# A change to a kernel

A Trainium2 kernel in raw Bass. Each change is traced through the code before it is run; then its result is given, and at the end why.

## The inputs

The reference program's inputs, by name, type and shape:

~~~text
x: float32 [8, 512, 512]
ctx_768: float32 [8, 512, 384]
L0_xattn_Wv: float32 [256, 512]
L0_xattn_bv: float32 [256]
L0_xattn_Wt: float32 [256, 384]
L0_xattn_bt: float32 [256]
L0_ffn_w1: float32 [2048, 512]
L0_ffn_conv_w: float32 [2048, 1, 3]
L0_ffn_conv_b: float32 [2048]
L0_ffn_w2: float32 [512, 2048]
L1_xattn_w_q: float32 [512, 512]
L1_xattn_b_q: float32 [512]
L1_xattn_w_k: float32 [384, 512]
L1_xattn_b_k: float32 [512]
L1_xattn_w_v: float32 [384, 512]
L1_xattn_b_v: float32 [512]
L1_xattn_w_o: float32 [512, 512]
L1_xattn_b_o: float32 [512]
L1_ffn_W_r: float32 [512, 512]
L1_ffn_W_k: float32 [512, 512]
L1_ffn_W_v: float32 [512, 512]
L1_ffn_mu_r: float32 [512]
L1_ffn_mu_k: float32 [512]
~~~

## The kernel

This version passes the check below. Parts that the changes do not touch are left out, as marked.

~~~python
from contextlib import ExitStack
import numpy as np
import concourse.bass as bass
from concourse import mybir
F32 = mybir.dt.float32
F16 = mybir.dt.float16
BF16 = mybir.dt.bfloat16
ALU = mybir.AluOpType
ACT = mybir.ActivationFunctionType
AX = mybir.AxisListType
P = 128
B, S, D = 8, 512, 512
DC, H0, F = 384, 256, 2048
NH, DH = 16, 32
TT = S // P
KD, KC, KH, KF = D // P, DC // P, H0 // P, F // P
# ... lines 17 to 20 left out
WS = 64.0
MROW = 3 * DH
MS = 64.0
class Tally:
    def __init__(self, sem, per, by=1, credited=None):
        self.sem, self.per, self.by = sem, per, by
# ... lines 27 to 30 left out
    def wait(self, eng, b, k):
        n = self.count(b, k)
        if isinstance(n, int) and n <= 1:
            return
        eng.wait_ge(self.sem, n)
        if not isinstance(n, int) and eng.engine in (mybir.EngineType.Pool, mybir.EngineType.DVE, mybir.EngineType.SP):
            eng.nop(nofuse=True)
def program(nc, x_d, ctx_d, wv_d, bv_d, wt_d, bt_d, w1_d, cw_d, cb_d, w2_d,
            wq_d, bq_d, wk_d, bk_d, wvv_d, bvv_d, wo_d, bo_d, wr_d, wkk_d, wvo_d, mur_d, muk_d, out_d):
    with ExitStack() as ctx:
        X = ctx.enter_context(nc.sbuf_tensor("X", [P, B * TT * D], F32))
        ident = ctx.enter_context(nc.sbuf_tensor("ident", [P, P], F32))
        ones = ctx.enter_context(nc.sbuf_tensor("ones", [P, P], F32))
        mhalf = ctx.enter_context(nc.sbuf_tensor("mhalf", [P, TT], F32))
        banks = [ctx.enter_context(nc.psum_tensor(f"bank{i}", [P, 512], F32)) for i in range(8)]
        def tile(b, q):
# ... lines 47 to 63 stand in the diff
        def _(e):
            for t in tallies:
                e.sem_inc(t.sem, 1 + (t.per * t.by if t in done else 0))
def norm_tools(env, a, sem, tally, load=None, parts=False):
    nc, X, tile = env["nc"], env["X"], env["tile"]
    st, mv, ve, rstd, z = a["st"], a["mv"], a["ve"], a["rstd"], a["z"]
    s_st, s_mv, s_ve, s_rstd, s_z, s_T = (tally(n, per) for n, per in
                                          (("st", TT), ("mv", TT), ("ve", 1), ("rstd", 1), ("z", TT), ("T", KD)))
    def stats(e, b, q):
        if load is not None and q == 0:
            load.wait(e, b, 1)
        e.bn_stats(st[:, q, :], tile(b, q)).then_inc(s_st.sem, 1)
    def moments(e, b):
        for q in range(TT):
            s_st.wait(e, b, q + 1)
            e.bn_aggr(mv[:, q, :], st[:, q, :]).then_inc(s_mv.sem, 1)
    def normalise(e, b, tiles=range(TT)):
        if 0 in tiles:
            s_rstd.wait(e, b, 1)
            s_T.wait(e, b, 0)
        for q in tiles:
            e.tensor_scalar(z[:, q, :], tile(b, q), mv[:, q, 0:1], rstd[:, q:q + 1],
                            ALU.subtract, ALU.mult).then_inc(s_z.sem, 1)
# ... lines 87 to 97 left out
    def chunk(e, b, c, bank, src=None):
        for q in range(TT):
            last = e.transpose(bank[:, q * P:(q + 1) * P], (src or z)[:, q, c * P:(c + 1) * P], env["ident"][:, :])
        last.then_inc(s_T.sem, 1)
# ... lines 102 to 128 left out
def cosine_attention(env, x_d, ctx_d, wv_d, bv_d, wt_d, bt_d, raw, w1_d, w2_d):
    nc, X, tile, banks, ident, ones = (env[k] for k in ("nc", "X", "tile", "banks", "ident", "ones"))
    with ExitStack() as ctx:
# ... lines 132 to 145 stand in the diff
        z, mv, rstd = a["z"], a["mv"], a["rstd"]
        T, PB, NT, NV, DB = banks[0:2] + banks[6:8], banks[2:4], banks[4], banks[5], banks[6:8] + banks[2:4]
        credited = []
        tally = lambda n, per, by=1: Tally(sem(n), per, by, credited)
        s_x, s_cf = tally("x", 1, 16), tally("cf", 1, 16)
        s_hi, s_lo, s_bias, s_const, s_ws = (sem(n) for n in ("hi", "lo", "bias", "const", "ws"))
        s_raw, s_next = [sem(f"raw{i}") for i in range(2)], [sem(f"next{i}") for i in range(2)]
        s_zh, s_zl = tally("zh", KD), tally("zl", KD)
        s_ch, s_cl = tally("ch", 1), tally("cl", 1)
# ... lines 155 to 160 left out
        stats, moments, normalise, ln_p, chunk, ln_t, s_T, s_z, s_rstd = norm_tools(env, a, sem, tally, s_x, parts=True)
        stage = pf[:, :, :].rearrange("p m s -> p (m s)")
        ws, wa, wvec = load_split([
            (wv_d.rearrange("(c p) n -> p c n", p=P), stage[:, 0:KD * H0], wvh[:, :], wvl[:, :]),
            (wt_d.rearrange("(c p) n -> p c n", p=P), stage[:, KD * H0:(KD + KC) * H0], wth[:, :], wtl[:, :])],
            s_raw, s_hi, s_lo)
# ... lines 167 to 196 left out
            def context(b):
                s_ch.wait(e, b, 1)
                e.tensor_tensor(cl[:, :, :], cf[:, :, :], ch[:, :, :], ALU.subtract).then_inc(s_cl.sem, 1)
# ... lines 200 to 217 left out
            def step(b, last):
                split(b, 0)
                split(b, 1)
                if not last:
                    ln_p(e, b + 1)
                    centre(b + 1)
                split(b, 2)
                split(b, 3)
                if not last:
                    context(b + 1)
                add(b)
# ... lines 229 to 231 left out
            def high(b, c):
                s_proj.wait(e, b, 0)
                s_T.wait(e, b, c + 1)
                e.activation(zh[:, c, :], T[c][:, :], ACT.Copy).then_inc(s_zh.sem, 1)
# ... lines 236 to 253 left out
            def context(b):
                s_cf.wait(e, b, 1)
                s_proj.wait(e, b, KH - 2 * KH)
                e.activation(ch[:, :, :], cf[:, :, :], ACT.Copy).then_inc(s_ch.sem, 1)
# ... lines 258 to 291 left out
            def low(b, c):
                s_zh.wait(e, b, c + 1)
                e.tensor_tensor(zl[:, c, :], T[c][:, :], zh[:, c, :], ALU.subtract).then_inc(s_zl.sem, 1)
# ... lines 295 to 342 left out
        def _(e):
# ... lines 344 to 386 left out
            def transposed(b, c, prev=None):
                if c == 0:
                    s_z.wait(e, b, TT)
                if prev is not None and c < 2:
                    s_zl.wait(e, prev, c + 1)
                if prev is not None and c >= 2:
                    s_y.wait(e, prev, c - 1)
                chunk(e, b, c, T[c])
# ... lines 395 to 397 left out
            def step(b, last):
                for i in range(2 * KH):
                    project(b, i)
                norms_t(b)
                norms_v(b, (0, 1))
                dots(b, 0)
                norms_v(b, (2, 3))
                for q in range(1, TT):
                    dots(b, q)
                if not last:
# ... lines 408 to 422 stand in the diff
        NG, NQ = 8, 8
        pairs = w1raw[:, :].rearrange("p (j s i) -> p j s i", s=S, i=2)
# ... lines 425 to 439 stand in the diff
        SECOND = (15, 16, 16, 17, 18, 18, 19, 20, 20, 21, 21, 22, 23, 23, 24, 25)
        BY_ACT = (1, 2, 5, 8, 10, 11, 12, 14)
        GROUPS = ((0, NG), (NG, 14), (14, KF))
# ... lines 443 to 449 stand in the diff
        HB, AB, OB = banks[0:3], banks[3], banks[4:8]
        NHB = len(HB)
        s_wd, s_ws, s_wp, s_wm, s_wt, s_wq, s_c = (sem(n) for n in ("wd", "ws", "wp", "wm", "wt", "wq", "c"))
        s_zh, s_zl = tally("zh", KD), tally("zl", KD)
        s_am, s_r1, s_r2 = tally("am", 3), tally("r1", TT), tally("r2", TT)
        s_h, s_y, s_c1, s_g = (tally(n, KF) for n in ("h", "y", "c1", "g"))
        s_t, s_c3, s_pk = tally("t", KF), tally("c3", KF), tally("pk", 2 * len(GROUPS) - 1)
        s_aT, s_am2, s_rs2, s_bc, s_s2b = (tally(n, k) for n, k in
                                                 (("aT", 1), ("am2", 3), ("rs2", 1), ("bc", 1), ("s2b", 1)))
        s_u, s_gq = tally("u", KF), tally("gq", KF - len(BY_ACT))
# ... lines 460 to 466 stand in the diff
        nact = lambda r: sum(i < r for i in BY_ACT)
        hb = lambda odd, j: HB[(j + odd) % NHB][:, :]
        first_bank = lambda c: banks[3 - c % 2]
# ... lines 470 to 483 left out
        def steps(e, step):
            step(0, 0, False, False, True, True)
            step(1, 1, True, False, True, True)
# ... lines 487 to 494 stand in the diff
        def _(e):
# ... lines 496 to 501 stand in the diff
            e.memset(round_c[:, :], ROUND).then_inc(s_c, 1)
            e.memset(shift[:, :], RAISE).then_inc(s_c, 1)
            e.memset(nshift[:, :], -SHIFT).then_inc(s_c, 1)
            def scaled(b, odd, r):
# ... lines 506 to 508 left out
                e.tensor_tensor(o, o, s2b[:, :], ALU.mult).then_inc(s_u.sem, 1)
# ... lines 510 to 523 stand in the diff
                            scaled(b - 2, odd, r)
                    if has_a:
# ... lines 526 to 538 left out
            s_s2b.wait(e, B - 1, 1)
# ... lines 540 to 545 stand in the diff
                s_h.wait(e, b - 1, 0)
                s_T.wait(e, b, c + 1)
                e.activation(zh(odd, c), bank[:, :], ACT.Copy).then_inc(s_zh.sem, 1)
# ... lines 549 to 555 stand in the diff
                e.activation(t[:, (j + odd) % NTP, 0:S - 1], hb(odd, j)[:, 1:S], ACT.Copy,
                             scale=cwm[:, 3 * j + 2:3 * j + 3]).then_inc(s_t.sem, 1)
            def silu(b, odd, j, reused):
                s_c3.wait(e, b, j + 1)
                if reused:
                    if j < NG:
# ... lines 562 to 568 stand in the diff
                e.activation(gq[:, r % NQ, :], g(odd, ORDER[r]), ACT.Identity, bias=shift[:, 0:1]).then_inc(s_ga.sem, 1)
# ... lines 570 to 578 left out
            def spread_out(b):
                s_u.wait(e, b, 0)
                s_bc.wait(e, b, 1)
                e.activation(s2b[:, :], AB[:, :], ACT.Copy).then_inc(s_s2b.sem, 1)
            def settled(n, i):
                e.wait_ge(s_wt, 2 * (KD * n + i + 1))
                r, q = ((w1raw, w1q), (w2raw, w2q))[n]
# ... lines 586 to 592 stand in the diff
                        mine += [(b - 2, odd, r) for r in in_step(lambda r: act_step(r) - KF, j) if on_act(r)]
                    if has_a:
# ... lines 595 to 609 left out
                    if has_a and not has_c and j == 1:
                        e.wait_ge(s_ws, 2)
                        e.activation(w2sum[:, :], AB[:, :], ACT.Copy).then_inc(s_wq, 1)
                    if ahead2 and j >= 12:
                        normalised(b + 2, j - 12)
                    late_by = 0 if has_a else 2
# ... lines 616 to 622 stand in the diff
            e.activation(ident16[:, :], ident[:, :], ACT.Copy).then_inc(s_c, 1)
# ... lines 624 to 636 left out
            e.wait_ge(s_wq, 1)
            steps(e, step)
            silu(B - 1, 1, KF - 2, True)
            silu(B - 1, 1, KF - 1, True)
# ... lines 641 to 648 stand in the diff
        @block.vector
        def _(e):
# ... lines 651 to 681 left out
            def low(b, odd, c, bank):
                s_zh.wait(e, b, c + 1)
                e.tensor_tensor(zl(odd, c), bank[:, :], zh(odd, c), ALU.subtract).then_inc(s_zl.sem, 1)
# ... lines 685 to 687 left out
                e.tensor_scalar(gq[:, r % NQ, :], g(odd, ORDER[r]), RAISE, None, ALU.add).then_inc(s_gq.sem, 1)
# ... lines 689 to 695 stand in the diff
                lo, hi = GROUPS[k]
                s_g.wait(e, b, hi)
                if k == 0:
                    s_aT.wait(e, b, 0)
                    s_pk.wait(e, b, 0)
# ... lines 701 to 717 left out
            def residual(b, odd, q):
                s_rs2.wait(e, b, 1)
                s_l2.wait(e, b, KF + q)
                e.scalar_tensor_tensor(tile(b, q), OB[q][:, :], rs2[:, odd, q:q + 1], tile(b, q),
                                       ALU.mult, ALU.add).then_inc(s_res.sem, 1)
            def back(b, odd):
                s_am2.wait(e, b, 2)
# ... lines 725 to 731 stand in the diff
                        for r in in_step(lambda r: dve_step(r) - KF, j):
# ... lines 733 to 752 left out
                        largest(b, odd, (10, 15).index(j))
# ... lines 754 to 762 stand in the diff
                        if j == 7:
                            moments(e, b + 2)
# ... lines 765 to 807 left out
        def _(e):
# ... lines 809 to 837 left out
            def linear2(b, r, split=False):
                if r == 0:
                    s_res.wait(e, b, 0)
                    if split:
                        s_zl.wait(e, b + 2, KD)
# ... lines 843 to 856 stand in the diff
                        for r in in_step(lambda r: SECOND[r] - KF, j):
# ... lines 858 to 864 stand in the diff
                        for i in range(KF):
                            last = e.matmul(AB[:, :], ident16[:, :], w2q[:, i * D:(i + 1) * D],
                                            start=(i == 0), stop=(i == KF - 1))
                        last.then_inc(s_ws, 1)
                    if has_a and j == 4:
                        if not has_c:
                            e.wait_ge(s_wq, 3)
# ... lines 872 to 880 stand in the diff
            for c in range(KD):
                s_zl.wait(e, 0, max(c - 1, 0))
                chunk(e, 0, c, first_bank(c))
            e.wait_ge(s_wq, 1)
# ... lines 885 to 891 left out
            s_res.wait(e, B - 1, 0)
            unshift()
            for r in range(KF):
                if r in TAIL_SHARED:
                    e.wait_ge(s_ga.sem, s_ga.count(B - 1, TAIL_SHARED.index(r) + 1))
# ... lines 897 to 903 stand in the diff
# ... lines 904 to 918 left out
    with ExitStack() as ctx:
        sb = lambda n, shape, dt=F32: ctx.enter_context(nc.sbuf_tensor("s_" + n, shape, dt))
        sem = lambda n: ctx.enter_context(nc.semaphore("s_" + n))
        credited = []
        tally = lambda n, per, by=1: Tally(sem(n), per, by, credited)
        z = sb("z", [P, TT, D])
# ... lines 925 to 934 stand in the diff
        wl = dict(q=part_w(wq, KD, 1), k=part_w(wkv, KC, 1), v=part_w(wkv, KC, 3), o=sb("wol", [P, KD * D], F16)[:, :])
        bq, bk, bv, bo = sb("bq", [P, NG]), sb("bk", [P, NG]), sb("bv", [P, NG]), sb("bo", [P, D])
        qkf = sb("qkf", [P, S])
        QA, KA = sb("QA", [P, NG, 4, S], F16), sb("KA", [P, NG, 4, S], F16)
        V = sb("V", [P, NG, TT, 4 * DH])
        mx, mrow = sb("mx", [P, TT, 4]), sb("mrow", [4, S], F16)
        E = sb("E", [P, 12, S])
# ... lines 942 to 946 left out
        raw_k, raw_r = flat(QA[:, 0:2, :, :]), flat(QA[:, 2:4, :, :])
        part = [flat(KA[:, 0:1, :, :])[:, k * S:(k + 1) * S] for k in range(2)]
        xf = [flat(KA[:, 1:2, :, :])[:, k * S:(k + 1) * S] for k in range(2)] + [qkf[:, :]]
        mixed_h = [(wq[:, 0:KD * D], wq[:, KD * D:]), (wkv[:, 0:KD * D], wkv[:, KD * D:2 * KD * D])]
        SC, MX, NUM, DEN, R6, R7 = banks[0:2], banks[2:4], banks[4], banks[5], banks[6], banks[7]
        s_hi, s_lo, s_b, s_c = (sem(n) for n in ("hi", "lo", "b", "c"))
        s_raw = [sem(f"raw{i}") for i in range(4)]
        s_cf = tally("cf", 1, 16)
        s_zh, s_zl, s_ch, s_cl = tally("zh", KD), tally("zl", KD), tally("ch", KC), tally("cl", 1)
        s_p, s_qkf, s_qkh, s_qkl = (tally(n, 2 * NG) for n in ("p", "qkf", "qkh", "qkl"))
        s_vp, s_V = tally("vp", NG), tally("V", NG)
# ... lines 958 to 963 left out
# ... lines 964 to 976 stand in the diff
        def steps(step, e, unrolled=False):
# ... lines 978 to 991 left out
        def stack(e, b, m, w):
# ... lines 993 to 997 left out
            parts = ((qkh, qkh, qkl), (qkh, qkl, qkh))[w]
            for i in range(3):
# ... lines 1000 to 1006 stand in the diff
            def context(b):
                s_cl.wait(e, b, 0)
                e.dma_start(cf[:, :, :], (ctx_d[bass.ds(b * DC, DC), :]).rearrange("(c p) s -> p c s", p=P))\
                    .then_inc(s_cf.sem, 16)
            def step(b, m, first, last):
                proj = what(b, m, first, last)[0]
                if m == 0 and not last:
                    context(b + 1)
                if proj:
                    stack(e, *proj, 0)
# ... lines 1017 to 1032 stand in the diff
            e.dma_start(mu[:, KD:2 * KD], mur_d).then_inc(s_raw[2], 16)
# ... lines 1034 to 1046 stand in the diff
            def low(b, m, w):
                s_sh[(m - 1) % NG][w].wait(e, b, NSH if m else 0)
                s_qkh.wait(e, b, 2 * m + w + 1)
                e.tensor_tensor(qkl[:, w, :], qkf[:, :], qkh[:, w, :], ALU.subtract).then_inc(s_qkl.sem, 1)
# ... lines 1051 to 1065 left out
            def step(b, m, first, last):
                proj, nxt, div = what(b, m, first, last)
                if proj:
                    if m == 2:
                        context(b + 1)
                    low(*proj, 0)
                    low(*proj, 1)
# ... lines 1073 to 1079 stand in the diff
                if last and m == 3:
# ... lines 1081 to 1085 left out
                if m == 0:
                    ln_p(e, b + 1)
                summed(b, m, 1, 0)
# ... lines 1089 to 1095 stand in the diff
                low(0, m, 1)
# ... lines 1097 to 1107 left out
        def _(e):
            def high(b, c, bank):
                s_p.wait(e, b, -1)
                s_T.wait(e, b, c + 1)
                e.activation(zh[:, c, :], bank[:, :], ACT.Copy).then_inc(s_zh.sem, 1)
            def context(b, c):
                s_cf.wait(e, b, 1)
                s_vp.wait(e, b, 0)
                e.activation(ch[:, c, :], cf[:, c, :], ACT.Copy).then_inc(s_ch.sem, 1)
            def queries(b, m, w):
                s_qkl.wait(e, b, 2 * m + w)
                s_p.wait(e, b, 2 * m + w + 1)
                e.activation(qkf[:, :], (R6, R7)[w][:, :], ACT.Identity, bias=(bq, bk)[w][:, m:m + 1],
                             scale=1 / WS).then_inc(s_qkf.sem, 1)
# ... lines 1122 to 1131 stand in the diff
                if k == 0:
# ... lines 1133 to 1178 left out
            def step(b, m, first, last):
# ... lines 1180 to 1187 left out
                for u in range(UNITS):
# ... lines 1189 to 1202 left out
                    if proj and u == min(V_UNITS[m][-1] + 1, UNITS - 1):
                        values(*proj)
                    if m == 2 and u == A_LATE:
# ... lines 1206 to 1231 stand in the diff
            for q in range(TT):
                cols = slice(q * P, (q + 1) * P)
                e.wait_ge(s_an.sem, s_an.count(B - 1, NG) + q)
                e.activation(AT[:, 1, cols], AT[:, 1, cols], ACT.Identity, bias=bv[:, NG - 1:NG]).then_inc(s_ab.sem, 1)
                e.wait_ge(s_ab.sem, s_ab.count(B - 1, NG) + q)
# ... lines 1237 to 1243 stand in the diff
        @block.vector
        def _(e):
            def low(b, c, bank):
                s_zh.wait(e, b, c + 1)
                e.tensor_tensor(zl[:, c, :], bank[:, :], zh[:, c, :], ALU.subtract)\
                    .then_inc(s_zl.sem, 1)
# ... lines 1250 to 1273 left out
            def step(b, m, first, last):
# ... lines 1275 to 1282 left out
                for u in range(UNITS):
                    if m == 1 and not first and u in RESIDUAL:
                        residual(b - 1, RESIDUAL[u])
                    if m == 1 and not last and u - 1 in T_UNITS:
# ... lines 1287 to 1296 stand in the diff
                            mix(XF_UNITS.index(u))
# ... lines 1298 to 1304 left out
                    if m == 0:
                        if u in STATS_UNITS:
                            stats(e, b + 1, STATS_UNITS.index(u))
                        if u == STATS_UNITS[-1]:
# ... lines 1309 to 1325 stand in the diff
                cols = slice(i * P, (i + 1) * P)
# ... lines 1327 to 1330 left out
            for q in range(TT):
                if q:
# ... lines 1333 to 1339 stand in the diff
        @block.tensor
        def _(e):
# ... lines 1342 to 1349 left out
            def queries(b, m, w, c):
                n, k, xh, xl = (("q", KD, zh, zl), ("k", KC, ch, cl))[w]
                if c == 0:
                    if m == 0:
                        (s_zl, s_cl)[w].wait(e, b, (KD, 1)[w])
# ... lines 1355 to 1357 left out
                cols = lambda x: lambda c: x[n][:, c * D + m * P:c * D + (m + 1) * P]
# ... lines 1359 to 1367 stand in the diff
                cols = lambda x: lambda c: x["v"][:, c * D + m * P:c * D + (m + 1) * P]
                for c in range(KC):
                    last = product(banks[i][:, t * P:(t + 1) * P], rows(ch), rows(cl), cols(wh), cols(wl), c, KC)
                if t == TT - 1:
                    last.then_inc(s_vp.sem, 1)
# ... lines 1373 to 1407 left out
            def transposed(b, c, end=False):
                if c == 0:
                    s_z.wait(e, b, TT)
                take(7)
                chunk(e, b, c, R7)
                reader[7] = (s_zh if end else s_zl, b, c + 1)
# ... lines 1414 to 1426 left out
            def step(b, m, first, last):
# ... lines 1428 to 1447 left out
                for u in range(UNITS):
# ... lines 1449 to 1460 left out
                    if proj and u in V_UNITS[m]:
                        values(*proj, V_UNITS[m].index(u))
                    if div and u == DN_LATE:
# ... lines 1464 to 1493 stand in the diff
            denominators(B - 1, NG - 1, 1)
# ... lines 1495 to 1497 left out
def channel_mix(env, wvo_d, out_d):
    nc, X, tile, banks, ident = (env[k] for k in ("nc", "X", "tile", "banks", "ident"))
    with ExitStack() as ctx:
        sb = lambda n, shape, dt=F32: ctx.enter_context(nc.sbuf_tensor("m_" + n, shape, dt))
        sem = lambda n: ctx.enter_context(nc.semaphore("m_" + n))
        credited = []
        tally = lambda n, per, by=1: Tally(sem(n), per, by, credited)
        a = dict(st=sb("st", [P, TT, 6]), mv=sb("mv", [P, TT, 2]), ve=sb("ve", [P, TT]), rstd=sb("rstd", [P, TT]),
                 z=sb("z", [P, TT, D]))
        zz, cx, wq, wkv, mu, omu = (env[k] for k in ("zz", "cx", "wq", "wkv", "mu", "omu"))
        stage = sb("stage", [P, KD * D])
        zf = zz[:, :].bitcast(F32).rearrange("p (c s) -> p c s", s=S + 1)
        part, xf = sb("part", [P, 2, S]), sb("xf", [P, 3, S])
# ... lines 1511 to 1517 left out
        s_hi, s_lo = sem("hi"), sem("lo")
        s_raw = [sem("raw")]
# ... lines 1520 to 1525 left out
        ln_v, ln_p, ln_t, s_T, s_z = norm_tools(env, a, sem, tally)
        ws, wa, wvec = load_split([(wvo_d.rearrange("(c p) n -> p c n", p=P), stage[:, :], wh[2], wl[2])], s_raw, s_hi, s_lo)
# ... lines 1528 to 1552 left out
            def step(b, last):
                if not last:
                    ln_p(e, b + 1)
                squared(b)
                if not last:
                    mixed(b + 1)
# ... lines 1559 to 1563 left out
            def transposed(b):
                s_xf.wait(e, b, 0)
                for c in range(KD):
                    s_T.wait(e, b, c + 1)
                    e.activation(zf[:, c, 1:S + 1], T[c % 2][:, :], ACT.Copy).then_inc(s_zf.sem, 1)
# ... lines 1569 to 1669 left out
            def values(b):
                for q in range(TT):
                    if q == 0:
                        s_kl.wait(e, b, KD)
                    s_y.wait(e, b, max(q - 1, 0))
                    rows = lambda x: lambda c: x[:, c, q * P:(q + 1) * P]
                    product(VB[q % 2][:, :], rows(kh), rows(kl), lambda c: wh[2][:, c * D:(c + 1) * D],
                            lambda c: wl[2][:, c * D:(c + 1) * D], KD).then_inc(s_vp.sem, 1)
            def step(b, last, first=False):
                keys(b)
                if not last:
                    ln_t(e, b + 1, T, s_zf)
                gates(b)
                if first:
                    e.wait_ge(s_lo, 1)
                values(b)
# ... lines 1686 to 1722 left out
~~~

## The check

Each version is built for the chip and then run in the instruction-level simulator with its race detector on. The run must end, and the outputs must be finite and agree with the reference within bounds. A version can fail by a data race, a semaphore race, a deadlock, NaN or inf, wrong values, a read of memory that it has not written, or a refusal by the build. The simulator fills memory that was never written with NaN and refuses most reads of bytes that still belong to an earlier tile.

## Change 1, to the kernel above

~~~diff
--- before.py
+++ after.py
@@ -47,17 +47,22 @@
             return X[:, bass.ds(b * (TT * D) + q * D, D)]
         wsum = ctx.enter_context(nc.sbuf_tensor("wsum", [P, 2 * B], F32))
         env = dict(nc=nc, wsum=wsum, X=X, ident=ident, ones=ones, mhalf=mhalf, banks=banks, tile=tile)
+        sm = lambda n, shape, dt=F32: ctx.enter_context(nc.sbuf_tensor("sm_" + n, shape, dt))
+        env.update(zz=sm("zz", [P, 2 * KD * (S + 1)], F16), cx=sm("cx", [P, 4 * KD * S], F16),
+                   wq=sm("wq", [P, 2 * KD * D], F16), wkv=sm("wkv", [P, 4 * KC * D], F16),
+                   mu=sm("mu", [P, 2 * KD]), omu=sm("omu", [P, 2 * KD]))
+        rows_of = lambda x, lo, hi: x[:, lo * S:hi * S].rearrange("p (c s) -> p c s", s=S)
+        zz, cx = env["zz"], env["cx"]
+        env.update(rows_of=rows_of, zh=rows_of(zz, 0, KD), zl=rows_of(zz, KD, 2 * KD),
+                   cf=cx[:, 0:2 * KC * S].bitcast(F32).rearrange("p (c s) -> p c s", s=S),
+                   ch=rows_of(cx, 2 * KC, 3 * KC), cl=rows_of(cx, 3 * KC, 4 * KC),
+                   z=env["wkv"][:, 0:2 * TT * D].bitcast(F32).rearrange("p (q d) -> p q d", d=D))
         with ExitStack() as ffn:
             raw = [ffn.enter_context(nc.sbuf_tensor(n, [P, KD * F], F32)) for n in ("w1raw", "w2raw")]
             cosine_attention(env, x_d, ctx_d, wv_d, bv_d, wt_d, bt_d, raw, w1_d, w2_d)
-            ternary_ffn(env, raw, w1_d, cw_d, cb_d, w2_d)
-        with ExitStack() as both:
-            sm = lambda n, shape, dt=F32: both.enter_context(nc.sbuf_tensor("sm_" + n, shape, dt))
-            env.update(zz=sm("zz", [P, 2 * KD * (S + 1)], F16), cx=sm("cx", [P, 4 * KD * S], F16),
-                       wq=sm("wq", [P, 2 * KD * D], F16), wkv=sm("wkv", [P, 4 * KC * D], F16),
-                       mu=sm("mu", [P, 2 * KD]), omu=sm("omu", [P, 2 * KD]))
-            softmax_attention(env, ctx_d, wq_d, bq_d, wk_d, bk_d, wvv_d, bvv_d, wo_d, bo_d, wr_d, wkk_d, mur_d, muk_d)
-            channel_mix(env, wvo_d, out_d)
+            ternary_ffn(env, raw, w1_d, cw_d, cb_d, w2_d, ctx_d, wq_d, wk_d)
+        softmax_attention(env, ctx_d, bq_d, bk_d, wvv_d, bvv_d, wo_d, bo_d, wr_d, wkk_d, mur_d, muk_d)
+        channel_mix(env, wvo_d, out_d)
 def credit(nc, tallies, done=()):
     with nc.Block() as block:
         @block.sync
@@ -132,14 +137,13 @@
         sb = lambda n, shape, dt=F32: ctx.enter_context(nc.sbuf_tensor("a_" + n, shape, dt))
         sem = lambda n: ctx.enter_context(nc.semaphore("a_" + n))
         a = dict(st=sb("st", [P, TT, 6]), mv=sb("mv", [P, TT, 2]), ve=sb("ve", [P, TT]), rstd=sb("rstd", [P, TT]),
-                 z=sb("z", [P, TT, D]))
-        zh, zl = sb("zh", [P, KD, S], F16), sb("zl", [P, KD, S], F16)
-        cf, ch, cl = sb("cf", [P, KC, S]), sb("ch", [P, KC, S], F16), sb("cl", [P, KC, S], F16)
+                 z=env["z"])
+        zh, zl, cf, ch, cl = (env[k] for k in ("zh", "zl", "cf", "ch", "cl"))
         wvh, wvl = sb("wvh", [P, KD * H0], F16), sb("wvl", [P, KD * H0], F16)
         wth, wtl = sb("wth", [P, KC * H0], F16), sb("wtl", [P, KC * H0], F16)
         bias = sb("bias", [P, 2 * KH])
         pf, sq = sb("pf", [P, 2 * KH, S]), sb("sq", [P, 2 * KH, S])
-        ph, pl = sb("ph", [P, 2 * KH, S], F16), sb("pl", [P, 2 * KH, S], F16)
+        ph, pl = (env["rows_of"](env["wq"], k * 2 * KH, (k + 1) * 2 * KH) for k in range(2))
         nt, nmr = sb("nt", [P, S]), sb("nmr", [P, TT])
         nv, rv = sb("nv", [P, TT]), sb("rv", [P, TT])
         w, y = sb("w", [P, 2, S]), sb("y", [P, 2, S])
@@ -408,15 +412,16 @@
                     for c in range(KD):
                         transposed(b + 1, c, b)
             steps(e, step)
-def ternary_ffn(env, raw, w1_d, cw_d, cb_d, w2_d):
-    nc, X, tile, banks, ident, ones = (env[k] for k in ("nc", "X", "tile", "banks", "ident", "ones"))
+def ternary_ffn(env, raw, w1_d, cw_d, cb_d, w2_d, ctx_d, wq_d, wk_d):
+    nc, X, banks, ident, ones = (env[k] for k in ("nc", "X", "banks", "ident", "ones"))
+    tile = lambda b, q: env["tile"](0 if isinstance(b, int) and b == B else b, q)
     with ExitStack() as ctx:
         sb = lambda n, shape, dt=F32: ctx.enter_context(nc.sbuf_tensor("f_" + n, shape, dt))
         sem = lambda n: ctx.enter_context(nc.semaphore("f_" + n))
         credited = []
         tally = lambda n, per, by=1: Tally(sem(n), per, by, credited)
         a = dict(st=sb("st", [P, TT, 6]), mv=sb("mv", [P, TT, 2]), ve=sb("ve", [P, TT]), rstd=sb("rstd", [P, TT]),
-                 z=sb("z", [P, TT, D]))
+                 z=env["z"])
         z, mv, rstd = a["z"], a["mv"], a["rstd"]
         w1q, w2q = sb("w1q", [P, KD * F], F16), sb("w2q", [P, KF * D], F16)
         w1raw, w2raw = raw
@@ -425,15 +430,19 @@
         gq = w2raw[:, 0:NQ * S].rearrange("p (j s) -> p j s", s=S)
         whole16 = w2raw[:, 0:NQ * S].bitcast(F16).rearrange("p (j s t) -> p j s t", s=S, t=2)
         others = w2raw[:, NQ * S:].rearrange("p (j s i) -> p j s i", s=S, i=2)
-        zhs, zls = sb("zh", [P, 2, KD, S], F16), sb("zl", [P, 2, KD, S], F16)
-        zh = lambda odd, c: zhs[:, odd, c, :]
-        zl = lambda odd, c: zls[:, odd, c, :]
+        zz, wq, wkv, cf, ch, cl = (env[k] for k in ("zz", "wq", "wkv", "cf", "ch", "cl"))
+        zh = lambda odd, c: (zz, wq)[odd][:, c * S:(c + 1) * S]
+        zl = lambda odd, c: (zz, wq)[odd][:, (KD + c) * S:(KD + c + 1) * S]
+        raw_q = w1q[:, 0:2 * KD * D].bitcast(F32)
+        raw_k = w1q[:, 2 * KD * D:2 * (KD + KC) * D].bitcast(F32)
+        next_h = (wq[:, 0:KD * D], wkv[:, 0:KC * D])
+        next_l = (wq[:, KD * D:2 * KD * D], wkv[:, KC * D:2 * KC * D])
         cw, cwm, cb = sb("cw", [P, 3 * KF]), sb("cwm", [P, 3 * KF]), sb("cb", [P, KF])
         nmr = sb("nmr", [P, TT])
         am, s1, rs1 = sb("am", [P, TT]), sb("s1", [P, TT]), sb("rs1", [P, TT])
         am2, q2, s2, rs2 = sb("am2", [P, TT]), sb("q2", [P, TT]), sb("s2", [P, TT]), sb("rs2", [P, 2, TT])
-        part, top = sb("part", [P, S]), sb("top", [P, S])
-        s2b = sb("s2b", [P, S])
+        slot32 = lambda x, k: env[x][:, 2 * k * S:2 * (k + 1) * S].bitcast(F32)
+        part, top, s2b = slot32("cx", 2), slot32("cx", 6), slot32("cx", 7)
         NY, NTP = 4, 3
         ORDER = tuple(range(NG, KF)) + tuple(range(NG))
         SCALED = (7, 8, 8, 9, 10, 10, 11, 12, 13, 14, 15, 15, 16, 17, 18, 19)
@@ -443,7 +452,8 @@
         SHIFT = 1536.0
         RAISE = ROUND + 0x6600
         TAIL_SHARED = (2, 4, 7, 9, 12, 14)
-        y, t = sb("y", [P, NY, S]), sb("t", [P, NTP, S])
+        y = [slot32("wkv", 4), slot32("wkv", 5), slot32("cx", 0), slot32("cx", 1)]
+        t = env["cx"][:, 2 * KC * S:4 * KC * S].bitcast(F32).rearrange("p (n s) -> p n s", s=S)
         wsum, wm, wr = sb("wsum", [P, 2]), sb("wm", [P, 2]), sb("wr", [P, 2])
         nround, round_c, shift = sb("nround", [P, 1]), sb("round", [P, 1]), sb("shift", [P, 1])
         ident16, nshift, w2sum = sb("ident16", [P, P], F16), sb("nshift", [P, P], F16), sb("w2sum", [P, D], F16)
@@ -460,7 +470,7 @@
         s_nmr, s_ga = tally("nmr", 2), tally("ga", len(BY_ACT))
         s_l2, s_res = tally("l2", KF + TT - 1), tally("res", TT)
         s_tm = sem("tm")
-        stats, moments, normalise, ln_p, chunk, ln_t, s_T, s_z, s_rstd = norm_tools(env, a, sem, tally, parts=True)
+        stats, moments, normalise, ln_p, chunk, ln_t, s_T, s_z, s_rstd = norm_tools(dict(env, tile=tile), a, sem, tally, parts=True)
         def g(odd, j):
             return (others if odd and j < NG else pairs)[:, j // 2, :, j % 2]
         on_act = lambda r: r in BY_ACT
@@ -487,8 +497,8 @@
             with e.Fori(1, B // 2 - 1) as pair:
                 step(pair * 2, 0, True, True, True, True)
                 step(pair * 2 + 1, 1, True, True, True, True)
-            step(B - 2, 0, True, True, True, False)
-            step(B - 1, 1, True, True, False, False)
+            step(B - 2, 0, True, True, True, True)
+            step(B - 1, 1, True, True, False, False, True)
         credit(nc, credited)
         block = ctx.enter_context(nc.Block())
         @block.sync
@@ -496,6 +506,13 @@
             e.dma_start(cw[:, :], cw_d).then_inc(s_wd, 16)
             e.dma_start(cb[:, :], cb_d).then_inc(s_wd, 16)
             e.wait_ge(s_wd, 32)
+            s_h.wait(e, B - 1, KF)
+            for r, d in ((raw_q, wq_d), (raw_k, wk_d)):
+                e.dma_start(r.rearrange("p (c n) -> p c n", n=D), d.rearrange("(c p) n -> p c n", p=P)).then_inc(s_wd, 16)
+            e.wait_ge(s_wd, 64)
+            s_g.wait(e, B - 1, KF)
+            s_pk.wait(e, B - 1, s_pk.per)
+            e.dma_start(cf, ctx_d[0:DC, :].rearrange("(c p) s -> p c s", p=P)).then_inc(s_wd, 16)
         @block.gpsimd
         def _(e):
             e.memset(nround[:, :], -ROUND).then_inc(s_c, 1)
@@ -510,14 +527,14 @@
             def tap(b, odd, j):
                 s_t.wait(e, b, j + 1)
                 s_c1.wait(e, b, j + 1)
-                o = y[:, j % NY, 0:S - 1]
+                o = y[j % NY][:, 0:S - 1]
                 e.tensor_tensor(o, o, t[:, (j + odd) % NTP, 0:S - 1], ALU.add).then_inc(s_c3.sem, 1)
             def centre(b):
                 s_rstd.wait(e, b, 1)
                 e.tensor_tensor(nmr[:, :], mv[:, :, 0], rstd[:, :], ALU.mult).then_inc(s_nmr.sem, 1)
                 s_nmr.wait(e, b, 1)
                 e.tensor_scalar(nmr[:, :], nmr[:, :], -1.0, None, ALU.mult).then_inc(s_nmr.sem, 1)
-            def step(b, odd, has_a, has_c, ahead, ahead2):
+            def step(b, odd, has_a, has_c, ahead, ahead2, extra=False):
                 for j in range(KF):
                     if has_c:
                         for r in in_step(lambda r: SCALED[r] - KF, j):
@@ -540,6 +557,11 @@
             for r in TAIL_SHARED:
                 o = g(1, ORDER[r])
                 e.tensor_tensor(o, o, s2b[:, :], ALU.mult).then_inc(s_u.sem, 1)
+            for n, r in enumerate((raw_q, raw_k)):
+                e.wait_ge(s_wq, 5 + 2 * n)
+                e.tensor_tensor(next_l[n], r, next_h[n], ALU.subtract).then_inc(s_c, 1)
+            e.wait_ge(s_wq, 8)
+            e.tensor_tensor(cl, cf, ch, ALU.subtract).then_inc(s_c, 1)
         @block.scalar
         def _(e):
             def high(b, odd, c, bank):
@@ -549,7 +571,7 @@
             def middle(b, odd, j):
                 s_g.wait(e, b, j - NY + 1)
                 s_h.wait(e, b, j + 1)
-                e.activation(y[:, j % NY, :], hb(odd, j), ACT.Identity, bias=cb[:, j:j + 1],
+                e.activation(y[j % NY], hb(odd, j), ACT.Identity, bias=cb[:, j:j + 1],
                              scale=cwm[:, 3 * j + 1:3 * j + 2]).then_inc(s_y.sem, 1)
             def late(b, odd, j):
                 s_c3.wait(e, b, j + 1 - NTP if odd or j >= NTP else min(j - 1, 0))
@@ -562,7 +584,7 @@
                         rounded(e, b - 2, NG + j)
                     else:
                         rounded(e, b - 1, j - NG)
-                e.activation(g(odd, j), y[:, j % NY, :], ACT.Silu).then_inc(s_g.sem, 1)
+                e.activation(g(odd, j), y[j % NY], ACT.Silu).then_inc(s_g.sem, 1)
             def whole(b, odd, r):
                 slot(e, b, r)
                 s_u.wait(e, b, r + 1)
@@ -586,7 +608,7 @@
                 last = e.activation(q[:, i * F:(i + 1) * F], r[:, i * F:(i + 1) * F], ACT.Identity, bias=nround[:, 0:1])
                 if i == KD - 1:
                     last.then_inc(s_wq, 1)
-            def step(b, odd, has_a, has_c, ahead, ahead2):
+            def step(b, odd, has_a, has_c, ahead, ahead2, extra=False):
                 for j in range(KF):
                     mine = []
                     if has_c:
@@ -616,7 +638,7 @@
                     if ahead and j - late_by in (4, 5):
                         rescaled(b + 1, 2 * (j - late_by - 4))
                         rescaled(b + 1, 2 * (j - late_by - 4) + 1)
-                    if ahead:
+                    if ahead or extra:
                         for c in in_step(lambda c: (10, 11, 11, 12)[c] if c < KD else -1, j):
                             high(b + 1, 1 - odd, c, zbank(c))
             e.wait_ge(s_c, 4)
@@ -641,8 +663,19 @@
             for r in (10, 11, 12, 14):
                 whole(B - 2, 0, r)
             spread_out(B - 1)
+            e.wait_ge(s_wd, 64)
+            s_T.wait(e, B, KD)
+            s_c3.wait(e, B - 1, KF)
             for n, r in enumerate(TAIL_SHARED):
                 o = g(1, ORDER[r])
+                if n in (0, 2):
+                    e.activation((raw_q, raw_k)[n // 2], (raw_q, raw_k)[n // 2], ACT.Copy, scale=WS).then_inc(s_wq, 1)
+                if n in (1, 3):
+                    e.wait_ge(s_wq, 3 + n)
+                    e.activation(next_h[n // 2], (raw_q, raw_k)[n // 2], ACT.Copy).then_inc(s_wq, 1)
+                if n == 4:
+                    e.wait_ge(s_wd, 80)
+                    e.activation(ch, cf, ACT.Copy).then_inc(s_wq, 1)
                 e.wait_ge(s_u.sem, s_u.count(B - 1, n + 1))
                 slot(e, B - 1, r)
                 e.activation(gq[:, r % NQ, :], o, ACT.Identity, bias=shift[:, 0:1]).then_inc(s_ga.sem, 1)
@@ -689,7 +722,7 @@
             def taps(b, odd, j):
                 s_y.wait(e, b, j + 1)
                 s_t.wait(e, b, j + 1)
-                h, o = hb(odd, j), y[:, j % NY, :]
+                h, o = hb(odd, j), y[j % NY]
                 e.scalar_tensor_tensor(o[:, 1:S], h[:, 0:S - 1], cwm[:, 3 * j:3 * j + 1], o[:, 1:S],
                                        ALU.mult, ALU.add).then_inc(s_c1.sem, 1)
             def largest(b, odd, k):
@@ -725,7 +758,7 @@
                 s_res.wait(e, b - 1, 0)
                 e.tensor_scalar(rs2[:, odd, :], q2[:, :], wm[:, 1:2], None, ALU.mult)\
                     .then_inc(s_rs2.sem, 1)
-            def step(b, odd, has_a, has_c, ahead, ahead2):
+            def step(b, odd, has_a, has_c, ahead, ahead2, extra=False):
                 for j in range(KF):
                     taps(b, odd, j)
                     if has_c:
@@ -754,9 +787,11 @@
                     if has_c and j in (8, 9):
                         residual(b - 2, odd, 2 * (j - 8))
                         residual(b - 2, odd, 2 * (j - 8) + 1)
-                    if ahead:
+                    if ahead or extra:
                         for c in in_step(lambda c: (11, 11, 12, 12)[c] if c < KD else -1, j):
                             low(b + 1, 1 - odd, c, zbank(c))
+                    if ahead2 and isinstance(b, int) and b == B - 2 and j == 0:
+                        s_res.wait(e, 1, 0)
                     if ahead2:
                         for q in in_step(lambda q: (4, 5, 6, 6)[q] if q < TT else -1, j):
                             stats(e, b + 2, q)
@@ -843,14 +878,14 @@
                     unshift()
                 rounded(e, b, r)
                 products(r)
-            def transposed(b, c, has_c):
+            def transposed(b, c, has_c, extra):
                 if c == 0:
-                    s_r2.wait(e, b, TT)
+                    (s_z if extra else s_r2).wait(e, b, TT)
                     s_s2b.wait(e, b - 1, 0)
                 elif has_c:
                     s_res.wait(e, b - 3, c)
                 chunk(e, b, c, zbank(c))
-            def step(b, odd, has_a, has_c, ahead, ahead2):
+            def step(b, odd, has_a, has_c, ahead, ahead2, extra=False):
                 for j in range(KF):
                     linear1(b, odd, j)
                     if has_c:
@@ -858,7 +893,7 @@
                             linear2(b - 2, r)
                     if has_a:
                         for r in in_step(lambda r: SECOND[r], j):
-                            linear2(b - 1, r, ahead)
+                            linear2(b - 1, r, ahead or extra)
                     if not has_a and j == 15:
                         e.wait_ge(s_wq, 2)
                         s_zl.wait(e, b + 1, 1)
@@ -872,9 +907,9 @@
                         maxima(b - 1)
                     if has_a and j == 7:
                         spread(b - 1)
-                    if ahead:
+                    if ahead or extra:
                         for c in in_step(lambda c: (10, 11, 12, 12)[c] if c < KD else -1, j):
-                            transposed(b + 1, c, has_c)
+                            transposed(b + 1, c, has_c, extra)
             e.wait_ge(s_ws, 1)
             e.matmul(HB[0][:, 0:2], ones[:, :], wsum[:, :], start=True, stop=True).then_inc(s_wp, 1)
             s_r2.wait(e, 0, TT)
@@ -897,7 +932,7 @@
                 else:
                     e.wait_ge(s_gq.sem, s_gq.count(B - 1, sum(i not in TAIL_SHARED for i in range(r + 1))))
                 products(r)
-def softmax_attention(env, ctx_d, wq_d, bq_d, wk_d, bk_d, wv_d, bv_d, wo_d, bo_d, wr_d, wkk_d, mur_d, muk_d):
+def softmax_attention(env, ctx_d, bq_d, bk_d, wv_d, bv_d, wo_d, bo_d, wr_d, wkk_d, mur_d, muk_d):
     nc, X, tile, banks, ident, ones = (env[k] for k in ("nc", "X", "tile", "banks", "ident", "ones"))
     UNITS = 4 * TT
     NSH = 12
@@ -925,10 +960,7 @@
         a = dict(st=sb("st", [P, TT, 6]), mv=sb("mv", [P, TT, 2]), ve=sb("ve", [P, TT]), rstd=sb("rstd", [P, TT]),
                  z=z)
         zz, cx, wq, wkv, mu, omu = (env[k] for k in ("zz", "cx", "wq", "wkv", "mu", "omu"))
-        rows_of = lambda x, lo, hi: x[:, lo * S:hi * S].rearrange("p (c s) -> p c s", s=S)
-        zh, zl = rows_of(zz, 0, KD), rows_of(zz, KD, 2 * KD)
-        cf = cx[:, 0:2 * KC * S].bitcast(F32).rearrange("p (c s) -> p c s", s=S)
-        ch, cl = rows_of(cx, 2 * KC, 3 * KC), rows_of(cx, 3 * KC, 4 * KC)
+        rows_of, zh, zl, cf, ch, cl = (env[k] for k in ("rows_of", "zh", "zl", "cf", "ch", "cl"))
         qkh, qkl = rows_of(cx, 4 * KC, 4 * KC + 2), rows_of(cx, 4 * KC + 2, 4 * KC + 4)
         part_w = lambda x, k, i: x[:, i * k * D:(i + 1) * k * D]
         wh = dict(q=part_w(wq, KD, 0), k=part_w(wkv, KC, 0), v=part_w(wkv, KC, 2), o=sb("woh", [P, KD * D], F16)[:, :])
@@ -964,13 +996,13 @@
         s_rc, s_an = tally("rc", 4 * NG), tally("an", NG)
         s_ab, s_ah, s_al = (tally(n, NG) for n in ("ab", "ah", "al"))
         s_o, s_res, s_bo = tally("o", TT), tally("res", TT), tally("bo", TT)
+        begun = len(credited)
         s_part, s_xf, s_xh, s_xl = (tally(n, 2 * KD) for n in ("part", "xf", "xh", "xl"))
         norm_env = dict(env, tile=lambda b, q: tile(0 if isinstance(b, int) and b == B else b, q))
         stats, moments, normalise, ln_p, chunk, ln_t, s_T, s_z, s_rstd = norm_tools(norm_env, a, sem, tally, parts=True)
-        qs, es = QA[:, :, :, :].rearrange("p m h s -> p (m h s)").bitcast(F32), E[:, :, :].rearrange("p u s -> p (u s)")
+        es = E[:, :, :].rearrange("p u s -> p (u s)")
         ws, wa, wvec = load_split([(d.rearrange("(c p) n -> p c n", p=P), st[:, o:o + k * D], wh[n][:, :], wl[n][:, :])
-                                   for n, k, d, st, o in (("q", KD, wq_d, qs, 0), ("k", KC, wk_d, qs, KD * D),
-                                                          ("v", KC, wv_d, es, 0), ("o", KD, wo_d, es, KD * D))],
+                                   for n, k, d, st, o in (("v", KC, wv_d, es, 0), ("o", KD, wo_d, es, KD * D))],
                                   s_raw, s_hi, s_lo)
         def group(b, m, ahead):
             return (b, m + ahead) if m + ahead < NG else (b + 1, m + ahead - NG)
@@ -1000,7 +1032,7 @@
                 for h in range(4):
                     e.dma_start(dst[i * DH:(i + 1) * DH, m, h, :], parts[i][h * DH:(h + 1) * DH, w, :])\
                         .then_inc(s_sh[m][w].sem, 16)
-        credit(nc, credited)
+        credit(nc, credited, [s_zh, s_zl, s_cf, s_ch, s_cl, *credited[begun + 4:]])
         block = ctx.enter_context(nc.Block())
         @block.sync
         def _(e):
@@ -1017,16 +1049,16 @@
                     stack(e, *proj, 1)
                 if last and m == 2:
                     e.wait_ge(s_sc.sem, s_sc.count(b, 16 * 2))
+                    e.wait_ge(s_raw[2], 32)
                     e.dma_start(raw_k.rearrange("p (c n) -> p c n", n=D), wkk_d.rearrange("(c p) n -> p c n", p=P))\
-                        .then_inc(s_raw[0], 16)
+                        .then_inc(s_raw[2], 16)
             for dst, src in ((bq, bq_d), (bk, bk_d)):
                 e.dma_start(dst[:, :], src).then_inc(s_b, 16)
             ws(e, (0,))
-            context(0)
-            ws(e, (1, 2, 3))
             for dst, src in ((bv, bv_d), (bo, bo_d)):
                 e.dma_start(dst[:, :], src).then_inc(s_b, 16)
             stack(e, 0, 0, 0)
+            ws(e, (1,))
             stack(e, 0, 1, 0)
             stack(e, 0, 1, 1)
             e.dma_start(mu[:, 0:KD], muk_d).then_inc(s_raw[2], 16)
@@ -1034,13 +1066,9 @@
             steps(step, e)
             e.wait_ge(s_sc.sem, s_sc.count(B - 1, 16 * NG))
             e.dma_start(raw_r.rearrange("p (c n) -> p c n", n=D), wr_d.rearrange("(c p) n -> p c n", p=P))\
-                .then_inc(s_raw[1], 16)
+                .then_inc(s_raw[3], 16)
         @block.gpsimd
         def _(e):
-            ln_p(e, 0)
-            s_z.wait(e, 0, TT)
-            e.memset(KA[MROW:MROW + 1, :, :, :], MS).then_inc(s_c, 1)
-            e.wait_ge(s_c, 1)
             def context(b):
                 s_ch.wait(e, b, KC)
                 e.tensor_tensor(cl[:, :, :], cf[:, :, :], ch[:, :, :], ALU.subtract).then_inc(s_cl.sem, 1)
@@ -1073,7 +1101,7 @@
                 if last and m == 1:
                     s_p.wait(e, b, 2 * NG - 1)
                     e.memset(zf[:, :, 0:1], 0.0).then_inc(s_c, 1)
-                    e.wait_ge(s_raw[2], 48)
+                    e.wait_ge(s_raw[2], 32)
                     e.tensor_scalar(omu[:, :], mu[:, :], -1.0, 1.0, ALU.mult, ALU.add).then_inc(s_c, 1)
                 summed(b, m, 0, 0)
                 summed(b, m, 0, 1)
@@ -1089,7 +1117,6 @@
                 summed(b, m, 1, 1)
                 if div and m != 1:
                     divided(*div)
-            context(0)
             e.wait_ge(s_b, 64)
             for m in range(2):
                 low(0, m, 0)
@@ -1122,10 +1149,10 @@
                 s_sh[(m - 1) % NG][w].wait(e, b, NSH if m else 0)
                 s_qkf.wait(e, b, 2 * m + w + 1)
                 e.activation(qkh[:, w, :], qkf[:, :], ACT.Copy).then_inc(s_qkh.sem, 1)
-            def values(b, m):
+            def values(b, m, bank=None):
                 s_pv.wait(e, b, 16 * (m + 1) - 16 * NG)
                 s_vp.wait(e, b, m + 1)
-                e.activation(V[:, m, :, :], (R6, R7)[m == 3][:, :].rearrange("p (t d) -> p t d", t=TT), ACT.Copy, scale=1 / WS)\
+                e.activation(V[:, m, :, :], (bank or (R6, R7)[m == 3])[:, :].rearrange("p (t d) -> p t d", t=TT), ACT.Copy, scale=1 / WS)\
                     .then_inc(s_V.sem, 1)
             def exponential(b, m, u):
                 k, h = divmod(u, 4)
@@ -1206,26 +1233,19 @@
                         divided(b, 0)
                     if div and m != 1 and u == A_UNIT:
                         divided(*div)
-            wa(e, (0,))
-            high(0, 0, R7)
-            high(0, 1, R6)
-            for c in range(KC):
-                context(0, c)
-            high(0, 2, R7)
-            high(0, 3, R6)
-            wa(e, (1, 2))
             e.wait_ge(s_b, 64)
-            e.wait_ge(s_c, 1)
             queries(0, 0, 0)
             queries(0, 0, 1)
+            wa(e, (0,))
             stack(e, 0, 0, 1)
+            for m in range(2):
+                values(0, m, SC[m])
             queries(0, 1, 0)
             queries(0, 1, 1)
-            wa(e, (3,))
+            wa(e, (1,))
+            e.wait_ge(s_c, 1)
             rows(0, 0)
-            values(0, 0)
-            values(0, 1)
-            e.wait_ge(s_lo, 4)
+            e.wait_ge(s_lo, 2)
             steps(step, e, unrolled=True)
             numerators(B - 1, NG - 1)
             s_o.wait(e, B - 1, 0)
@@ -1237,7 +1257,7 @@
                 e.activation(ath[:, NG - 1, cols], AT[:, 1, cols], ACT.Copy).then_inc(s_ah.sem, 1)
             for i in range(KD + 1, 2 * KD + 1):
                 mix(i)
-            e.wait_ge(s_raw[1], 32)
+            e.wait_ge(s_raw[3], 16)
             s_p.wait(e, B - 1, 2 * NG)
             s_vp.wait(e, B - 1, NG)
             e.activation(mixed_h[1][0], raw_r, ACT.Copy, scale=WS).then_inc(s_hi, 1)
@@ -1287,10 +1307,10 @@
                         low(b + 1, T_UNITS.index(u - 1), R7)
                     if last and m == 3:
                         if u == 1:
-                            e.wait_ge(s_raw[0], 32)
+                            e.wait_ge(s_raw[2], 48)
                             s_p.wait(e, b, 2 * NG - 1)
                             e.tensor_scalar(mixed_h[0][0], raw_k, WS, None, ALU.mult).then_inc(s_lo, 1)
-                            e.wait_ge(s_lo, 5)
+                            e.wait_ge(s_lo, 3)
                             e.scalar_tensor_tensor(mixed_h[0][1], raw_k, WS, mixed_h[0][0], ALU.mult, ALU.subtract)\
                                 .then_inc(s_lo, 1)
                         if u in XF_UNITS:
@@ -1309,17 +1329,11 @@
                             moments(e, b + 1)
                     if m == 1 and u < TT:
                         normalise(e, b + 1, (u,))
-            for q in range(TT):
-                stats(e, 0, q)
-            moments(e, 0)
-            normalise(e, 0)
+            e.memset(KA[MROW:MROW + 1, :, :, :], MS).then_inc(s_c, 1)
             wvec(e, (0,))
-            for c in range(KD):
-                low(0, c, (R7, R6)[c % 2])
-            wvec(e, (1, 2))
             for k in range(UNITS):
                 maximum(0, 0, k)
-            wvec(e, (3,))
+            wvec(e, (1,))
             steps(step, e)
             s_av.wait(e, B - 1, NG)
             for i in range(TT):
@@ -1333,7 +1347,7 @@
                     mix(KD + q)
                 residual(B - 1, q, (R6, R7)[q % 2])
                 if q == TT - 1:
-                    e.wait_ge(s_hi, 5)
+                    e.wait_ge(s_hi, 3)
                     s_p.wait(e, B - 1, 2 * NG)
                     e.scalar_tensor_tensor(mixed_h[1][1], raw_r, WS, mixed_h[1][0], ALU.mult, ALU.subtract)\
                         .then_inc(s_lo, 1)
@@ -1359,9 +1373,10 @@
                 last = product((R6, R7)[w][:, :], cols(wh), cols(wl), lambda c: xh[:, c, :], lambda c: xl[:, c, :], c, k)
                 if c == k - 1:
                     last.then_inc(s_p.sem, 1)
-            def values(b, m, t):
-                i = 6 + (m == 3)
-                if t == 0:
+            def values(b, m, t, i=None):
+                begin = i is not None
+                i = i if begin else 6 + (m == 3)
+                if t == 0 and not begin:
                     take(i)
                     reader[i] = (s_V, b, m + 1)
                 rows = lambda x: lambda c: x[:, c, t * P:(t + 1) * P]
@@ -1464,30 +1479,19 @@
                         denominators(*div, 1)
                     if u in PV_UNIT:
                         attend(b, m, PV_UNIT.index(u))
-            for c in range(KD):
-                if c > 1:
-                    s_zl.wait(e, 0, c - 1)
-                if c == 0:
-                    s_z.wait(e, 0, TT)
-                chunk(e, 0, c, (R7, R6)[c % 2])
+            for m in range(2):
+                for w, k in ((0, KD), (1, KC)):
+                    for c in range(k):
+                        queries(0, m, w, c)
             e.wait_ge(s_lo, 1)
-            s_zl.wait(e, 0, KD)
-            for c in range(KD):
-                queries(0, 0, 0, c)
-            e.wait_ge(s_lo, 2)
-            for c in range(KC):
-                queries(0, 0, 1, c)
-            for w, k in ((0, KD), (1, KC)):
-                for c in range(k):
-                    queries(0, 1, w, c)
+            for m in range(2):
+                for t in range(TT):
+                    values(0, m, t, m)
             for k in range(UNITS):
                 maximum(0, 0, k)
             rows(0, 0)
-            e.wait_ge(s_lo, 3)
-            for m in range(2):
-                for t in range(TT):
-                    values(0, m, t)
-            e.wait_ge(s_lo, 4)
+            s_V.wait(e, 0, 2)
+            e.wait_ge(s_lo, 2)
             steps(step, e)
             attend(B - 1, NG - 1, TT - 1)
             denominators(B - 1, NG - 1, 0)
~~~

### Trace

1. Hunks in order.
- `program`: `zz`, `cx`, `wq`, `wkv`, `mu`, `omu` are allocated up front, with views `zh`, `zl`, `cf`, `ch`, `cl`, `z`.
- `cosine_attention`: `z`, `zh`, `zl`, `cf`, `ch`, `cl`, `ph`, `pl` become views.
- `ternary_ffn` buffers: `z`, `zh/zl`, `y`, `t`, `part`, `top`, `s2b` become views; `raw_q`, `raw_k` are laid over `w1q`; `tile` maps batch 8 to 0.
- `ternary_ffn` schedule: `step(B-2)` gets `ahead2`, `step(B-1)` gets `extra`.
- `ternary_ffn` tail: sync loads `wq_d`, `wk_d` and context 0; scalar and gpsimd split them (`s_wd`, `s_wq`, `s_c`).
- `softmax_attention`: the batch-0 prologue goes, tallies are pre-credited, the first two `values` move to `SC`, and `s_raw`, `s_hi`, `s_lo` are renumbered.

2. Space in the FFN, bytes per partition. `X` 65536, `ident`+`ones` 1024, `mhalf` 16, outer `wsum` 64, `zz` 8208, `cx` 16384, `wq` 8192, `wkv` 12288, `mu`+`omu` 64, raw 65536: 177312. `w1q`+`w2q` add 32768; norm smalls 160; `cw`, `cwm`, `cb` 448; statistics 144; `[P,2]` and `[P,1]` tiles 36; `ident16`, `nshift`, `w2sum` 1536. The total is 212404. The Trainium skill's SBUF page gives about 208 KiB usable, 212992. The old FFN held 45056 bytes that leave and gains 45152, a growth of 96. Padding each small tile to 32 bytes adds about 332, still inside. Cosine: 177312+160+4096+3072+16+8192+8192+2048+48+4096+4096 = 211328, inside.

3. Overlaps in the views, in F16 elements. `wkv` has 6144: `z` 0..4096, `y[0]` 4096..5120, `y[1]` to 6144. `cx` has 8192: `y[2]`, `y[3]` 0..2048, `part` to 3072, `t` 3072..6144, `top` to 7168, `s2b` to 8192. These are disjoint. In cosine, `ph` and `pl` are the halves of `wq` (4096), and `zh`, `zl` take 4096 of the 4104 in `zz`. No live pair shares bytes.

4. Does `step(6)` read batch 0 before its residual? `stats(e, b + 2, q)` with b=6 reads `tile(8,q)`, mapped to tile 0, at j=4..6. At j=0 the vector engine does `s_res.wait(e, 1, 0)`, the count of all four batch-0 residuals, issued back in step 2. The scalar engine's normalised(8) comes at j=12..15. Its body is left out, but steady state passes b+2 the same way, and the transposes of batch 7 are issued at j=10..12. The tile lambda reaches `norm_tools` through `dict(env, tile=tile)`.

5. Batch 8 in step 7. PE `transposed(8,c)` waits `s_z.wait(8,TT)`, since no rescaling runs for it (`ahead` is false). So it transposes plain layer-norm values, which softmax needs. c=0 waits `s_s2b(7,0)`; c≥1 waits `s_res(5,c)`, whose residuals run at j=8,9 of step 7. Scalar `high(8, 0, c)` waits `s_h(7,0)`, so linear1(6) has released `zz`, while batch 7 reads `wq`. The destination `zz[0:2048]` is softmax `zh`, and `zz[2048:4096]` is `zl`.

6. Can the banks be overwritten while `low(8)` reads them? No linear1(8) follows to hold PE. But `linear2(b - 1, r, ahead or extra)` reaches r=0 at j=15 and waits `s_zl.wait(e, b + 2, KD)` with its b=6, that is batch 8 complete. `low(8)` is issued at j=11,12. All later tail matmuls follow in PE order. The wait closes this bank suspicion.

7. Sync tail. `s_h.wait(e, B-1, KF)` means linear1 is finished with `w1q` and `wq`. `raw_q` takes 0..4096 and `raw_k` 4096..7168 of 8192. `s_wd` goes 32, 64, 80, each later group issued after the former threshold was waited for, so 64 and 80 have one meaning each. The cf DMA covers `y[2]`, `y[3]` and `part`. `s_g(7,16)` covers the last silu reads of `y`; `s_pk(7,5)` covers all five counted maxima operations. The body of `largest` is left out; the printed count ends on its last group.

8. Scalar tail numbers. Before it `s_wq` is 3 (two weight settlements and `w2sum`; PE waits 3). n=0 makes 4; n=1 waits 3+1=4 and makes 5; n=2 makes 6; n=3 waits 6 and makes 7; n=4 waits `s_wd` 80 and makes 8. Gpsimd waits 5, 7, 8. The counts agree.

9. Destinations there. `next_h[0]` and `next_l[0]` fill `wq`, free because `s_wd` 64 follows `s_h`. `next_h[1]`, `next_l[1]` lie in `wkv` 0..3072, over `z`; `s_T.wait(e, B, KD)` says its last transposes are done. `ch` lies over `t`; `s_c3.wait(e, B-1, KF)` says gpsimd has read it all, and `cl` is written by gpsimd after `s_wq` 8. Could this deadlock? Gpsimd issues its tail multiplications before waiting for 5, so scalar's `s_u` waits are fed. Sync depends on `s_h`, `s_g`, `s_pk`, none of which needs scalar's loop. All gpsimd operands are SBUF.

10. Layout handed over. Softmax `wh["q"]` is `wq[0:2048]` and `wl["q"]` 2048..4096; `wh["k"]` is `wkv` 0..1536 and `wl["k"]` to 3072. They match, scaled by `WS` in place before the split. The weights are "(c p) n" in both.

11. Credits. `credit` adds 1+per*by for done tallies: `s_zl` becomes 5, matching the wait for (0,KD); `s_cl` 2; `s_cf` 17, and batch 1's DMA makes 33. `begun` precedes four tallies (`part`, `xf`, `xh`, `xl`), so `credited[begun + 4:]` is the six of `norm_tools`. Their batch 0 instructions are the ones removed; batch 1 continues the counts. The Tally lines that append and count are left out; the constants fit.

12. `s_raw[2]`: two mu DMAs give 32; sync waits 32, then raw_k makes 48, which vector waits for. `s_raw[3]` gets 16. Two `load_split` entries give `s_lo` 2 and `s_hi` 2; the later waits of 3 follow one more increment each. The old 5 was 4+1, so the shift by two is right.

13. Softmax prologue order. Scalar: queries(0,0), `wa(0)`, stack, `values` from `SC`, queries(0,1). PE: four query products, then `s_lo` 1, then values into banks 0 and 1. PE needs only scalar's first two queries to reuse R6 and R7, and vector's `wvec(0)` needs only `wa(0)`; no cycle. Sync issues `bv`, `bo` before `stack(0,0,0)`, so `s_b` reaches 64. `ws(1)` after that stack is needed only at `wa(1)`.

14. Is `SC` reused too soon? The printed names give maxima their own `MX`; the body of `maximum` is left out. PE does `s_V.wait(e, 0, 2)` before `steps`, so scores cannot overwrite values. `E` staging is released by scalar's `s_lo` 2.

15. The `KA` memset moves to vector, partition 96, apart from the stack's rows 0..95. Scalar waits `s_c` 1 before `rows(0,0)`, whose result the first scores need. Gpsimd's later `s_c` increments come in the last batch.

16. No fault is found. The riskiest access is the FFN tail overwriting `wkv` and `cx` while batch 8 finishes; `s_T.wait(e, B, KD)`, `s_c3` and the sync engine's `s_g`/`s_pk` waits close it. The remaining doubt is the tight SBUF total and the omitted bodies. The forecast is a pass.

Verdict before the run: it passes the check (chance of passing: 80 in 100).

### Result

The version passed the check. It also gave the right result on a Trainium2 chip.

## Why change 1 passed

A near version deadlocked:

~~~text
DeadlockException: Deadlock detected!
simulate(): machine quiescent with 6 timeline(s) still parked — deadlock:
  The program has branches, so an instruction said to be still to come may never run.
  Core 0: PE is stuck at I-6215 (EventSemaphore, just before kernel.py:105): f_z (Sem169) is 33 and must be >= 37. Everything found on this core that adds to it has run; ACT I-2891 (Activation, kernel.py:599) is the last in program order.
  Core 0: ACT is stuck at I-3180 (Activation, kernel.py:570): f_T (Sem170) is 33 and must be >= 34. PE I-6219 (Matmult, kernel.py:105) would add 1, but comes 4 instructions after I-6215, where PE is stuck; 3 more instructions would add to it.
[cut]
~~~

From that version to this one:

~~~diff
--- before.py
+++ after.py
@@ -498,5 +498,5 @@
                 step(pair * 2, 0, True, True, True, True)
                 step(pair * 2 + 1, 1, True, True, True, True)
-            step(B - 2, 0, True, True, True, False)
+            step(B - 2, 0, True, True, True, True)
             step(B - 1, 1, True, True, False, False, True)
         credit(nc, credited)
@@ -559,7 +559,7 @@
                 e.tensor_tensor(o, o, s2b[:, :], ALU.mult).then_inc(s_u.sem, 1)
             for n, r in enumerate((raw_q, raw_k)):
-                e.wait_ge(s_wq, 4 + n)
+                e.wait_ge(s_wq, 5 + 2 * n)
                 e.tensor_tensor(next_l[n], r, next_h[n], ALU.subtract).then_inc(s_c, 1)
-            e.wait_ge(s_wq, 6)
+            e.wait_ge(s_wq, 8)
             e.tensor_tensor(cl, cf, ch, ALU.subtract).then_inc(s_c, 1)
         @block.scalar
@@ -669,7 +669,10 @@
             for n, r in enumerate(TAIL_SHARED):
                 o = g(1, ORDER[r])
-                if n in (0, 1):
-                    e.activation(next_h[n], (raw_q, raw_k)[n], ACT.Copy, scale=WS).then_inc(s_wq, 1)
-                if n == 3:
+                if n in (0, 2):
+                    e.activation((raw_q, raw_k)[n // 2], (raw_q, raw_k)[n // 2], ACT.Copy, scale=WS).then_inc(s_wq, 1)
+                if n in (1, 3):
+                    e.wait_ge(s_wq, 3 + n)
+                    e.activation(next_h[n // 2], (raw_q, raw_k)[n // 2], ACT.Copy).then_inc(s_wq, 1)
+                if n == 4:
                     e.wait_ge(s_wd, 80)
                     e.activation(ch, cf, ACT.Copy).then_inc(s_wq, 1)
~~~

The likeliest place to break is layer norm for an extra batch, 8, in the FFN. In `step(B - 1, 1, True, True, False, False, True)` the tensor engine runs `transposed(8, c)`, and c=0 waits `(s_z if extra else s_r2).wait(e, b, TT)`. Its producer is the previous step: `step(B - 2, 0, True, True, True, True)` makes `ahead2` true, so vector runs `stats(e, b + 2, q)` and scalar runs `normalised(b + 2, j - 12)` with b=6.

The near version passed `False` there, so nothing normalised batch 8. Its message agrees: f_z is 33 and must reach 37. With a credit of 1 and four tiles per batch, 1+4*8=33 covers batches 0 to 7 and 1+4*9=37 includes batch 8. Everything found that adds to f_z had run.

Scalar's f_T wait follows: 1+4*8+1=34 is the first transpose of batch 8, behind the stuck tensor engine. The other parked timelines are not printed; they likely follow too.

The rule comes from code and message: a wait needs a step that makes its increments. The `tile` lambda and `s_res.wait(e, 1, 0)` keep those reads on finished batch 0.

The trace in hindsight. The forecast was right. Steps 4 and 5 together decide it: step 4 has `ahead2` produce batch 8, step 5 has the tensor engine wait for it. Neither adds up 33 and 37, and step 16 calls the FFN tail riskiest, while the near run broke at `s_z`.

Step 2 is false at "45152, a growth of 96": 8208+16384+8192+12288+64 is 45136, a growth of 80. Its totals 212404 and 211328 recount correctly. Its padding to 32 bytes is a guess.

Steps 4, 7, 11 and 14 rested partly on left-out bodies: `normalised`, `largest`, the Tally count and `maximum`. The passing run settles the fit in memory and, with the message, the credit of 1.

To carry over. When a pipelined loop's last step is made to consume one extra batch, check that the flag enabling that batch's producer is on in the earlier step, and compare the semaphore's final count with the wait.
